# A change to a kernel

A Trainium2 kernel in Tile. Each change is traced through the code before it is run; then its result is given, and at the end why.

## The inputs

From the reference program:

~~~python
kernel_name = 'mk_prb_d1_jaxref_r2_1632b0'
~~~

The reference program's inputs, by name, type and shape:

~~~text
L0_attn_x: float32 [8, 1024, 512]
L0_attn_wq: float32 [512, 16, 32]
L0_attn_wk: float32 [512, 16, 32]
L0_attn_wv: float32 [512, 16, 32]
L0_attn_wo: float32 [512, 512]
L0_attn_omega: float32 [128, 32]
L0_attn_ln1_g: float32 [512]
L0_attn_ln1_b: float32 [512]
L0_attn_w1: float32 [512, 2048]
L0_attn_b1: float32 [2048]
L0_attn_w2: float32 [2048, 512]
L0_attn_b2: float32 [512]
L0_attn_ln2_g: float32 [512]
L0_attn_ln2_b: float32 [512]
L0_ffn_W_r: float32 [512, 512]
L0_ffn_W_k: float32 [512, 512]
L0_ffn_W_v: float32 [512, 512]
L0_ffn_mu_r: float32 [512]
L0_ffn_mu_k: float32 [512]
~~~

## The kernel

This version passes the check below. Lines that stand in the diff are not repeated here, as marked.

~~~python
import math
from contextlib import ExitStack
import concourse.bass as bass
import concourse.tile as tile
from concourse import mybir
from concourse.masks import make_identity
from concourse._compat import with_exitstack
F32 = mybir.dt.float32
F16 = mybir.dt.float16
I32 = mybir.dt.int32
AF = mybir.ActivationFunctionType
ALU = mybir.AluOpType
AX = mybir.AxisListType
PSUM = bass.MemoryType.PSUM
DRAM = bass.MemoryType.DRAM
NB, S, D = 8, 1024, 512
H, HK, M = 16, 32, 128
# ... lines 18 to 23 stand in the diff
SV = 16.0
SU = 16.0
SG = 16.0
SKA = 4.0
KSC = 32.0 ** -0.25
EPSP = 0.375
LNA = math.log(EPSP / (1e-6 * 128.0 ** 0.5))
# ... lines 31 to 36 stand in the diff
    nc = tc.nc
    const = ctx.enter_context(tc.tile_pool(name="const", bufs=1))
    dram = ctx.enter_context(tc.tile_pool(name="dram", bufs=1, space=DRAM))
    ident = const.tile([128, 128], F32)
    make_identity(nc, ident)
    ident16 = const.tile([128, 128], F16)
    nc.vector.tensor_copy(ident16, ident)
    xn_d = [dram.tile([128, D], F32, name=f"xnd{i}") for i in range(NB * 8)]
    at_d = [dram.tile([128, D], F32, name=f"atd{i}") for i in range(NB * 8)]
    ff_d = [dram.tile([128, D], F32, name=f"ffd{i}") for i in range(NB * 8)]
    def split_w(pool, dst_h, dst_l, src, scale=SW, tag="e"):
        st = pool.tile([128, 512], F32, name="wst", tag=tag, bufs=4 if tag == "e" else 3)
# ... lines 49 to 55 stand in the diff
        mv = sm([128, n, 2], "mv")
        for i, t in enumerate(ts):
            st = pool.tile([128, 6], F32, name="bst" + tag, tag="bst" + tag)
            nc.vector.bn_stats(st, t)
            nc.vector.bn_aggr(mv[:, i, :], st)
        v = sm([128, n], "va")
        nc.vector.tensor_scalar(v, mv[:, :, 1], eps, None, ALU.add)
        y = sm([128, n], "rs")
        yi = y.bitcast(I32)
# ... lines 65 to 86 stand in the diff
        nc.gpsimd.memset(ones16, 1.0)
        o3 = sp.tile([96, 128], F32, tag="e", bufs=4, name="o3")
        nc.sync.dma_start(out=o3, in_=om3)
        omf = sp.tile([96, 128], F16, tag="e", bufs=4, name="omf")
        nc.scalar.activation(omf, o3, AF.Copy, scale=SU)
        oml = sp.tile([96, 128], F16, tag="e", bufs=4, name="oml")
        nc.vector.scalar_tensor_tensor(oml, o3, SU, omf, ALU.mult, ALU.subtract)
        oms = wp.tile([99, 128], F16)
        nc.gpsimd.memset(oms[96:99, :], -SU * SU)
        nc.vector.tensor_copy(oms[0:64, :], omf[0:64, :])
        nc.vector.tensor_copy(oms[64:96, :], oml[64:96, :])
        ee = wp.tile([96, 32], F16)
        nc.vector.memset(ee[64:96, :], 0.0)
        nc.vector.tensor_copy(ee[0:32, :], ident16[0:32, 0:32])
        nc.vector.tensor_copy(ee[32:64, :], ident16[32:64, 32:64])
        mur = wp.tile([128, 4], F32)
        nc.sync.dma_start(out=mur, in_=mu_r)
        muk = wp.tile([128, 4], F32)
        nc.sync.dma_start(out=muk, in_=mu_k)
        W = {}
# ... lines 107 to 118 stand in the diff
        kst = {}
        qst = {}
        kvp = {}
        kvz = {}
        ots = {}
        def L(b, j):
# ... lines 125 to 158 stand in the diff
                for a, w in ((0, 0), (0, 1), (1, 0)):
                    nc.tensor.matmul(
                        ps, sel_s(stat[a], c), sel_m(mov[w], c), start=(n == 0), stop=(n == 11)
                    )
# ... lines 163 to 174 stand in the diff
            nc.vector.scalar_tensor_tensor(v[:, :, 33:65], p3, sc, v[:, :, 0:32], ALU.mult, ALU.subtract)
        def proj_a(kind, b, u):
            blk, g = divmod(u, NG)
# ... lines 178 to 190 stand in the diff
            ud = stk[kind, b, u]
            sk = st([99, 4, BLK], F16, "sk" + kind, 3 if kind == "q" else 2)
            for r, z in ((0, 0), (32, 1), (64, 0)):
                nc.sync.dma_start(
                    out=sk[r:r + 32, :, :], in_=ud[:, z, :].rearrange("(j k) t -> k j t", j=4)
                )
            stk[kind, b, u] = sk
        def half_sq(kind, sk):
            ub = ptr.tile([128, 4, 4, 32], F32, name="ub", tag="tr")
            for t in range(4):
                for h in range(4):
                    nc.tensor.matmul(
                        ub[:, t, h, :], sk[0:96, h, t * 128:(t + 1) * 128], ee, start=True, stop=True
                    )
            sqs = st([128, 16, 32], F32, "e", 4)
            nc.scalar.activation(sqs, ub.rearrange("p t h k -> p (t h) k"), AF.Square, scale=1.0 / SU)
            sq = st([128, 16], F32, "sq")
            nc.vector.tensor_reduce(sq, sqs, AX.X, ALU.add)
            return sq
        def proj_tok(sk, t):
            pj = ppj.tile([128, 4, 128], F32, name="pj", tag="pj")
            for h in range(4):
                nc.tensor.matmul(
                    pj[:, h, :], sk[0:96, h, t * 128:(t + 1) * 128], oms[0:96, :], start=True, stop=True
                )
            return pj
        def KB(b, u):
            sk = stk["k", b, u]
            sq = half_sq("k", sk)
            nsq = st([128, 16], F32, "nsq", 1)
# ... lines 221 to 226 stand in the diff
                bi = st([128, 4], F32, "bik", 4)
                nc.vector.scalar_tensor_tensor(
                    bi, mx, -1.0 / (SU * SU), nsq[:, t * 4:t * 4 + 4], ALU.mult, ALU.add
                )
                e = st([128, 4, 128], F32, "e", 4)
                for h in range(4):
                    nc.scalar.activation(
                        e[:, h, :], pj[:, h, :], AF.Exp, bias=bi[:, h:h + 1], scale=1.0 / (SU * SU)
                    )
                nc.vector.tensor_scalar(e, e, EPSP, None, ALU.add)
                eh = st([128, 4, 128], F16, "ekh", 4)
                if t < KH_ACT:
                    nc.scalar.copy(eh, e)
                else:
                    nc.vector.tensor_copy(eh, e)
                el = st([128, 4, 128], F16, "ekl", 4)
                nc.gpsimd.tensor_tensor(el, e, eh, ALU.subtract)
                kst[b, u].append((eh, el))
        def KC(b, u):
# ... lines 246 to 251 stand in the diff
                    hh = g * 4 + h
                    nc.tensor.matmul(
                        ac[:, h, :], eh[:, h, :], v[:, hh, :], start=(t == 0 and h == 0), stop=False,
                        skip_group_check=True,
                    )
                    nc.tensor.matmul(
                        ac[:, h, 0:33], el[:, h, :], v[:, hh, 0:33], start=False,
                        stop=(t == 3 and h == 3), skip_group_check=True,
                    )
            if blk == 0:
                kp = st([128, 4, 65], F32, f"kvp{g}", 1)
                nc.vector.tensor_copy(kp, ac)
                kvp[b, g] = kp
            else:
                kp = kvp[b, g]
                kt = st([128, 4, 65], F32, "kvt", 1)
                nc.vector.tensor_tensor(kt, kp, ac, ALU.add)
                nc.gpsimd.tensor_tensor(kt[:, :, 0:32], kt[:, :, 0:32], kt[:, :, 33:65], ALU.add)
                z = st([128, 4, 66], F16, f"kvz{g}", 1)
                nc.vector.tensor_scalar(z[:, :, 0:33], kt[:, :, 0:33], SKV, None, ALU.mult)
                kr = st([128, 4, 33], F32, "kvr", 1)
                nc.vector.scalar_tensor_tensor(
# ... lines 274 to 279 stand in the diff
                nc.scalar.activation(ep, sm[:, :, 33:66], AF.Copy, scale=EPSP / L11)
                nc.vector.scalar_tensor_tensor(ep, sm[:, :, 0:33], EPSP, ep, ALU.mult, ALU.add)
                kvz[b, g] = (z, ep)
        def QB(b, u):
            sk = stk["q", b, u]
# ... lines 285 to 290 stand in the diff
            nc.vector.tensor_scalar(c0, mx, 1.0 / (SU * SU), None, ALU.mult)
            c1 = st([128, 4, 4], F32, "c1", 1)
            nc.vector.scalar_tensor_tensor(
                c1, sq.rearrange("p (t h) -> p t h", t=4), 0.5, c0, ALU.mult, ALU.add
            )
            cc = st([128, 4, 3, 4], F16, "cc")
            nc.vector.tensor_copy(cc[:, :, 0, :], c1)
            c2 = st([128, 4, 4], F32, "c2", 1)
# ... lines 299 to 304 stand in the diff
            ct = st([12, BLK], F16, "ct", 1)
            nc.scalar.copy(ct, tp.rearrange("p t k -> p (t k)"))
            cd = dram.tile([12, BLK], F16, name="cd", tag="cd", bufs=4)
            nc.sync.dma_start(out=cd, in_=ct)
            nc.sync.dma_start(out=sk[96:99, :, :], in_=cd.rearrange("(a h) t -> a h t", h=4))
        def QC(b, u):
# ... lines 311 to 317 stand in the diff
                eh = st([128, BLK], F16, "eqh", 6)
                if h < QH_ACT:
                    nc.scalar.copy(eh, e)
                else:
                    nc.vector.tensor_copy(eh, e)
                el = st([128, BLK], F16, "eql", 6)
                nc.gpsimd.tensor_tensor(el, e, eh, ALU.subtract)
                r.append((eh, el))
            qst[b, u] = r
# ... lines 327 to 334 stand in the diff
                    eh, el = qst[b, u][h]
                    nc.tensor.matmul(
                        ac[:, h, :], eh[:, tt], z[:, h, :], start=True, stop=False, skip_group_check=True
                    )
                    nc.tensor.matmul(
                        ac[:, h, 0:33], el[:, tt], z[:, h, 0:33], start=False, stop=True,
                        skip_group_check=True,
                    )
                nm = st([128, 4, 33], F32, "nm", 2)
                nc.vector.scalar_tensor_tensor(nm, ac[:, :, 33:66], 1.0 / L11, ep, ALU.mult, ALU.add)
# ... lines 345 to 374 stand in the diff
        mixd = {}
        kact = {}
# ... lines 377 to 388 stand in the diff
                nc.gpsimd.tensor_tensor(df, xs[:, 1:HB + 1], xs[:, 0:HB], ALU.subtract)
                for nm, mu in (("k", muk), ("r", mur)):
                    xm = st([128, HB], F32, "xm", 2)
                    nc.vector.scalar_tensor_tensor(xm, df, mu[:, c:c + 1], xs[:, 0:HB], ALU.mult, ALU.add)
                    mh, ml = res[nm]
                    nc.scalar.copy(mh[:, c, :], xm)
                    nc.vector.tensor_tensor(ml[:, c, :], xm, mh[:, c, :], ALU.subtract)
            mixd[b, hb] = res
# ... lines 397 to 402 stand in the diff
                    mm3(ps[:, e, :], W["fk"], mixd[b, hb]["k"], lambda t, c: t[:, c, ds], lambda t, c: t[:, c, :])
                kr = st([128, 2, HB], F32, "kr", 1)
                nc.scalar.activation(kr, ps, AF.Relu, scale=SKA ** 0.5 / (SX * SW))
                nc.gpsimd.tensor_tensor(kr, kr, kr, ALU.mult)
                ks = slice(d2 * 2, d2 * 2 + 2)
                nc.scalar.copy(kh[:, ks, :], kr)
                nc.vector.tensor_tensor(kl[:, ks, :], kr, kh[:, ks, :], ALU.subtract)
        def ffn_r(b, j):
            hb, t = divmod(j, 2)
            ps = pmm.tile([128, 512], F32, name="psr", tag="mm")
            tt = slice(t * 128, (t + 1) * 128)
            mm3(ps, mixd[b, hb]["r"], W["fr"], lambda a, c: a[:, c, tt], lambda a, c: a[:, c, :])
            r = st([128, 512], F32, "rsg", 2)
            nc.scalar.activation(r, ps, AF.Tanh, scale=0.5 / (SX * SW))
            rr[b, j] = r
        def ffn_o(b, j):
            hb, t = divmod(j, 2)
            ps = pmm.tile([128, 512], F32, name="psf", tag="mm")
            tt = slice(t * 128, (t + 1) * 128)
            mm3(ps, kact[b, hb], W["fv"], lambda a, c: a[:, c, tt], lambda a, c: a[:, c, :])
            r = rr[b, j]
# ... lines 424 to 498 stand in the diff
                for a, w in ((0, 0), (0, 1), (1, 0)):
                    nc.tensor.matmul(
                        ps, sel_s(stat[a], c), sel_m(mov[w], c), start=(n == 0), stop=(n == 11)
# ... lines 502 to 536 stand in the diff
            gh = st([128, BLK], F16, "gh", 3)
            nc.vector.tensor_scalar(gh, g, SG, None, ALU.mult)
            gl = st([128, BLK], F16, "gl", 3)
            nc.vector.scalar_tensor_tensor(gl, g, SG, gh, ALU.mult, ALU.subtract)
            gel[n, fc] = (gh, gl)
        def mlp2(n, fc):
# ... lines 543 to 549 stand in the diff
                nc.tensor.matmul(a, gh[:, tt], w2l[:, fc, :], start=False, stop=False)
                nc.tensor.matmul(a, gl[:, tt], w2h[:, fc, :], start=False, stop=(fc == 15))
        def fin(n):
            ys = [x1s[n][t][0] for t in range(4)]
            for t in range(4):
                nc.vector.scalar_tensor_tensor(
                    ys[t], accs[n, t], 1.0 / (SG * SW), ys[t], ALU.mult, ALU.add
                )
            for t, (mean, rs) in enumerate(ln_stats(sp, ys, 1e-6, "F")):
                i = n * 4 + t
# ... lines 560 to 568 stand in the diff
                nc.vector.tensor_tensor(y, y, xi, ALU.add)
                nc.sync.dma_start(out=out[i * 128:(i + 1) * 128, :], in_=y)
        for t in range(4):
            pre(0, t)
        for n in range(NBK):
            for fc in range(17):
                if fc < 16:
                    mlp1(n, fc)
                if fc >= 1:
                    mlp2(n, fc - 1)
                if 6 <= fc < 10 and n + 1 < NBK:
                    pre(n + 1, fc - 6)
            fin(n)
_INS = [
    "x", "wq", "wk", "wv", "wo", "om3", "ln1_g", "ln1_b", "w1", "b1", "w2", "b2",
    "ln2_g", "ln2_b", "wr", "wkk", "wvv", "mu_r", "mu_k",
]
def kernel(**inputs):
    import numpy as np
    import concourse.bacc as bacc
    from concourse.bass_utils import run_bass_kernel_spmd
    a = {k: np.asarray(v) for k, v in inputs.items()}
    A = lambda n: a["L0_attn_" + n]
    Fn = lambda n: a["L0_ffn_" + n]
    data = {
        "x": A("x").reshape(NB * S, D),
        "wq": A("wq").reshape(D, D),
        "wk": A("wk").reshape(D, D),
        "wv": A("wv").reshape(D, D),
        "wo": A("wo"),
        "om3": np.concatenate([A("omega").T] * 3, axis=0),
        "ln1_g": A("ln1_g"),
        "ln1_b": A("ln1_b"),
        "w1": A("w1"),
        "b1": A("b1").reshape(16, 128).T,
        "w2": A("w2"),
        "b2": A("b2"),
        "ln2_g": A("ln2_g"),
        "ln2_b": A("ln2_b"),
        "wr": Fn("W_r").T,
        "wkk": Fn("W_k").T,
        "wvv": Fn("W_v").T,
        "mu_r": Fn("mu_r").reshape(4, 128).T,
        "mu_k": Fn("mu_k").reshape(4, 128).T,
    }
    nc = bacc.Bacc("TRN2", target_bir_lowering=False, num_devices=1)
    arrays, args = {}, []
    for name in _INS:
        v = np.ascontiguousarray(data[name])
        arrays[f"in_{name}"] = v
        args.append(
# ... lines 620 to 626 stand in the diff
~~~

## The check

Each version is built for the chip and then run in the instruction-level simulator with its race detector on. The run must end, and the outputs must be finite and agree with the reference within bounds. A version can fail by a data race, a semaphore race, a deadlock, NaN or inf, wrong values, a read of memory that it has not written, or a refusal by the build. The simulator fills memory that was never written with NaN and refuses most reads of bytes that still belong to an earlier tile. Tile gives a tile its slot at its first write; tiles of one tag take their slots in the order in which the code first writes them, while other ready work may be reordered; a deadlock over slots is found when the kernel is built.

## Change 1, to the kernel above

~~~diff
--- before.py
+++ after.py
@@ -18,6 +18,7 @@
 FF = 2048
 NG = 4
 BLK = 512
+XO = 16
 NBK = NB * S // BLK
 SX = 4.0
 SW = 256.0
@@ -31,6 +32,23 @@
 SKV = 2.0 ** -2 / (2.0 ** 15 * SV)
 L11 = 2.0 ** 11
 KH_ACT, QH_ACT = 2, 4
+EARLY = {
+    "v", "skk", "ekh", "ekl", "kvp0", "kvp1", "kvp2", "kvp3", "kvt", "kvr", "xt", "mxk", "bik", "nsq",
+}
+LOW = {"xb", "mhk", "mlk", "mhr", "mlr", "kh", "kl", "rsg", "xs", "df", "xm", "kr", "skq"}
+FD0, FDEF = 56, 8
+LANES = {
+    "L": (0.0, 0.2),
+    "big": (0.0, 0.13),
+    "QB": (0.0, 0.1),
+    "KB": (0.06, 0.17),
+    "QC": (0.5, 0.13),
+    "KC": (0.04, 0.17),
+    "QD": (0.02, 0.17),
+    "QE": (0.5, 0.2),
+    "pl": (0.9, 0.02),
+    "mix": (0.03, 0.17),
+}
 @with_exitstack
 def block_kernel(ctx, tc, x, wq, wk, wv, wo, om3, ln1_g, ln1_b, w1, b1, w2, b2,
                  ln2_g, ln2_b, wr, wkk, wvv, mu_r, mu_k, out):
@@ -49,7 +67,7 @@
         nc.sync.dma_start(out=st, in_=src)
         nc.scalar.activation(dst_h, st, AF.Copy, scale=scale)
         nc.vector.scalar_tensor_tensor(dst_l, st, scale, dst_h, ALU.mult, ALU.subtract)
-    def ln_stats(pool, ts, eps, tag):
+    def ln_stats(pool, ts, eps, tag, scale=1.0):
         n = len(ts)
         def sm(shape, nm, dt=F32):
             return pool.tile(shape, dt, name=nm + tag, tag=nm + tag)
@@ -65,22 +83,50 @@
         nc.vector.tensor_scalar(yi, v.bitcast(I32), 1, None, ALU.logical_shift_right)
         nc.vector.tensor_scalar(yi, yi, -1, 0x5F3759DF, ALU.mult, ALU.add)
         w = sm([128, n], "nw")
-        for _ in range(3):
+        for f in (1.0, 1.0, scale):
             nc.vector.tensor_tensor(w, v, y, ALU.mult)
             nc.vector.tensor_tensor(w, w, y, ALU.mult)
-            nc.vector.tensor_scalar(w, w, -0.5, 1.5, ALU.mult, ALU.add)
+            nc.vector.tensor_scalar(w, w, -0.5 * f, 1.5 * f, ALU.mult, ALU.add)
             nc.vector.tensor_tensor(y, y, w, ALU.mult)
         return [(mv[:, i, 0:1], y[:, i:i + 1]) for i in range(n)]
+    bctx = ctx.enter_context(ExitStack())
+    def load_mlp(pool, w1h, w1l, w2h, w2l):
+        def stage():
+            return pool.tile([128, 512], F32, name="wst", tag="wst", bufs=3)
+        for q in range(4):
+            for c in range(4):
+                stg = stage()
+                nc.sync.dma_start(out=stg, in_=w1[c * 128:(c + 1) * 128, q * 512:(q + 1) * 512])
+                s4 = stg.rearrange("p (f k) -> p f k", f=4)
+                qs = slice(q * 4, q * 4 + 4)
+                nc.scalar.activation(w1h[:, qs, c, :], s4, AF.Copy, scale=SW)
+                nc.vector.scalar_tensor_tensor(
+                    w1l[:, qs, c, :], s4, SW, w1h[:, qs, c, :], ALU.mult, ALU.subtract
+                )
+                yield
+            for fc in range(q * 4, q * 4 + 4):
+                stg = stage()
+                nc.sync.dma_start(out=stg, in_=w2[fc * 128:(fc + 1) * 128, :])
+                nc.scalar.activation(w2h[:, fc, :], stg, AF.Copy, scale=SW)
+                nc.vector.scalar_tensor_tensor(
+                    w2l[:, fc, :], stg, SW, w2h[:, fc, :], ALU.mult, ALU.subtract
+                )
+                yield
     with ExitStack() as actx:
+        early = ExitStack()
+        wL = actx.enter_context(tc.tile_pool(name="wL", bufs=1))
+        spL = actx.enter_context(tc.tile_pool(name="spL", bufs=2))
         wp = actx.enter_context(tc.tile_pool(name="wA", bufs=1))
         sp = actx.enter_context(tc.tile_pool(name="spA", bufs=2))
+        wE = early.enter_context(tc.tile_pool(name="wE", bufs=1, side="right"))
+        spE = early.enter_context(tc.tile_pool(name="spE", bufs=2, side="right"))
+        ptr = actx.enter_context(tc.tile_pool(name="ptr", bufs=2, space=PSUM))
+        ppj = actx.enter_context(tc.tile_pool(name="ppj", bufs=3, space=PSUM))
+        pac = actx.enter_context(tc.tile_pool(name="pac", bufs=1, space=PSUM))
         pmm = actx.enter_context(tc.tile_pool(name="pmm", bufs=2, space=PSUM))
-        ptr = actx.enter_context(tc.tile_pool(name="ptr", bufs=2, space=PSUM))
-        ppj = actx.enter_context(tc.tile_pool(name="ppj", bufs=2, space=PSUM))
-        pac = actx.enter_context(tc.tile_pool(name="pac", bufs=1, space=PSUM))
-        ppt = actx.enter_context(tc.tile_pool(name="ppt", bufs=1, space=PSUM))
         def st(shape, dt, name, bufs=2):
-            return sp.tile(shape, dt, name=name, tag=name, bufs=bufs)
+            pool = spE if name in EARLY else spL if name in LOW else sp
+            return pool.tile(shape, dt, name=name, tag=name, bufs=bufs)
         b15 = wp.tile([128, 1], F32)
         nc.gpsimd.memset(b15, LNA)
         ones16 = wp.tile([128, 128], F16)
@@ -107,12 +153,14 @@
         for nm, src in (
             ("v", wv), ("k", wk), ("q", wq), ("fk", wkk), ("fr", wr), ("fv", wvv), ("o", wo)
         ):
-            wh = wp.tile([128, 4, 512], F16, name="wh" + nm)
-            wl = wp.tile([128, 4, 512], F16, name="wl" + nm)
+            pool = wE if nm in "vkq" else wp if nm == "o" else wL
+            wh = pool.tile([128, 4, 512], F16, name="wh" + nm)
+            wl = pool.tile([128, 4, 512], F16, name="wl" + nm)
             for c in range(4):
                 split_w(sp, wh[:, c, :], wl[:, c, :], src[c * 128:(c + 1) * 128, :])
             W[nm] = (wh, wl)
         xblk = {}
+        xbt = {}
         xst = {}
         vt = {}
         stk = {}
@@ -125,34 +173,34 @@
             blk = j // 4
             i = b * 8 + j
             if j % 4 == 0:
-                xp = (
-                    st([128, 4, BLK + 1], F16, "xh", 2),
-                    st([128, 4, BLK + 1], F16, "xl", 2),
-                )
-                for z in range(2):
-                    if blk == 0:
-                        nc.gpsimd.memset(xp[z][:, :, 0:1], 0.0)
-                    else:
-                        nc.gpsimd.tensor_copy(xp[z][:, :, 0:1], xblk[b, blk - 1][z][:, :, BLK:BLK + 1])
-                xblk[b, blk] = xp
+                xb = st([128, 2, 4, XO + BLK], F16, "xb", 2)
+                if blk == 0:
+                    nc.gpsimd.memset(xb[:, :, :, XO - 1:XO], 0.0)
+                else:
+                    nc.gpsimd.tensor_copy(
+                        xb[:, :, :, XO - 1:XO], xbt[b, blk - 1][:, :, :, XO + BLK - 1:XO + BLK]
+                    )
+                xbt[b, blk] = xb
+                xblk[b, blk] = (xb[:, 0], xb[:, 1])
+            xb = xbt[b, blk]
             if j % 2 == 0:
                 ts = []
                 for k in range(2):
-                    xt = st([128, D], F32, "xt", 3)
+                    xt = st([128, D], F32, "xt", 4)
                     nc.sync.dma_start(out=xt, in_=x[(i + k) * 128:(i + k + 1) * 128, :])
                     ts.append(xt)
-                xst[b, j // 2] = list(zip(ts, ln_stats(sp, ts, 1e-5, "L")))
-            xh, xl = xblk[b, blk]
-            tt = slice((j % 4) * 128 + 1, (j % 4) * 128 + 129)
+                xst[b, j // 2] = list(zip(ts, ln_stats(spE, ts, 1e-5, "L", SX)))
+            tt = slice((j % 4) * 128 + XO, (j % 4) * 128 + XO + 128)
             xt, (mean, rs) = xst[b, j // 2][j % 2]
-            xn = st([128, D], F32, "xn")
+            xn = xt
             nc.vector.tensor_scalar(xn, xt, mean, rs, ALU.subtract, ALU.mult)
             nc.sync.dma_start(out=xn_d[i], in_=xn)
-            tp = ptr.tile([128, 4, 128], F32, name="tpx", tag="tr")
-            for c in range(4):
-                nc.tensor.transpose(tp[:, c, :], xn[:, c * 128:(c + 1) * 128], ident)
-            nc.scalar.activation(xh[:, :, tt], tp, AF.Copy, scale=SX)
-            nc.vector.scalar_tensor_tensor(xl[:, :, tt], tp, SX, xh[:, :, tt], ALU.mult, ALU.subtract)
+            hl = st([128, 2, D], F16, "u2", 3)
+            nc.scalar.copy(hl[:, 0, :], xn)
+            nc.gpsimd.tensor_tensor(hl[:, 1, :], xn, hl[:, 0, :], ALU.subtract)
+            nc.sync.dma_start(
+                out=xb[:, :, :, tt], in_=hl.rearrange("p z (c k) -> p (z c) k", c=4), transpose=True
+            )
         def mm3(ps, stat, mov, sel_s, sel_m):
             n = 0
             for c in range(4):
@@ -163,12 +211,12 @@
                     n += 1
         def V(b, j):
             xp = xblk[b, j // 4]
-            tt = slice((j % 4) * 128 + 1, (j % 4) * 128 + 129)
+            tt = slice((j % 4) * 128 + XO, (j % 4) * 128 + XO + 128)
             ps = pmm.tile([128, 512], F32, name="psv", tag="mm")
             mm3(ps, xp, W["v"], lambda t, c: t[:, c, tt], lambda t, c: t[:, c, :])
             v = st([128, H, 65], F16, "v", 8)
             vt[b, j] = v
-            nc.gpsimd.memset(v[:, :, 32:33], SV)
+            nc.gpsimd.memset(v[:, :, 32:33], 1.0)
             p3 = ps.rearrange("p (h k) -> p h k", h=H)
             sc = SV / (SX * SW)
             nc.scalar.activation(v[:, :, 0:32], p3, AF.Copy, scale=sc)
@@ -178,13 +226,13 @@
             ps = pmm.tile([128, 512], F32, name="psu", tag="mm")
             gs = slice(g * 128, (g + 1) * 128)
             mm3(
-                ps, W[kind], xblk[b, blk], lambda t, c: t[:, c, gs], lambda t, c: t[:, c, 1:BLK + 1]
+                ps, W[kind], xblk[b, blk], lambda t, c: t[:, c, gs], lambda t, c: t[:, c, XO:XO + BLK]
             )
             sc = KSC * SU / (SX * SW)
             u2 = st([128, 2, BLK], F16, "u2", 3)
             nc.scalar.activation(u2[:, 0, :], ps, AF.Copy, scale=sc)
             nc.vector.scalar_tensor_tensor(u2[:, 1, :], ps, sc, u2[:, 0, :], ALU.mult, ALU.subtract)
-            ud = dram.tile([128, 2, BLK], F16, name="ud", tag="ud" + kind, bufs=6)
+            ud = dram.tile([128, 2, BLK], F16, name="ud", tag="ud" + kind, bufs=8)
             nc.sync.dma_start(out=ud, in_=u2)
             stk[kind, b, u] = ud
         def proj_l(kind, b, u):
@@ -221,6 +269,7 @@
             nc.vector.tensor_scalar(nsq, sq, -0.5, LNA, ALU.mult, ALU.add)
             kst[b, u] = []
             for t in range(4):
+                yield
                 pj = proj_tok(sk, t)
                 mx = st([128, 4], F32, "mxk", 4)
                 nc.vector.tensor_reduce(mx, pj, AX.X, ALU.max)
@@ -246,6 +295,8 @@
             blk, g = divmod(u, NG)
             ac = pac.tile([128, 4, 65], F32, name="ackv", tag="ac")
             for t in range(4):
+                if t:
+                    yield
                 eh, el = kst[b, u][t]
                 v = vt[b, blk * 4 + t]
                 for h in range(4):
@@ -274,6 +325,11 @@
                     kr, kt[:, :, 0:33], SKV, z[:, :, 0:33], ALU.mult, ALU.subtract
                 )
                 nc.vector.tensor_scalar(z[:, :, 33:66], kr, L11, None, ALU.mult)
+                kvz[b, g] = z
+        def KD(b, u):
+            blk, g = divmod(u, NG)
+            if blk == 1:
+                z = kvz[b, g]
                 sm = pac.tile([128, 4, 66], F32, name="acs", tag="ac")
                 nc.tensor.matmul(sm, ones16, z, start=True, stop=True)
                 ep = st([128, 4, 33], F32, f"eps{g}", 1)
@@ -285,6 +341,7 @@
             sq = half_sq("q", sk)
             mx = st([128, 4, 4], F32, "mxq")
             for t in range(4):
+                yield
                 pj = proj_tok(sk, t)
                 nc.vector.tensor_reduce(mx[:, t, :], pj, AX.X, ALU.max)
             c0 = st([128, 4, 4], F32, "c0", 1)
@@ -299,6 +356,7 @@
             nc.vector.tensor_tensor(c2, c1, cc[:, :, 0, :], ALU.subtract)
             nc.vector.tensor_copy(cc[:, :, 1, :], c2)
             nc.vector.tensor_tensor(cc[:, :, 2, :], c2, cc[:, :, 1, :], ALU.subtract)
+            yield
             tp = ptr.tile([12, 4, 128], F16, name="tpc", tag="tr")
             for t in range(4):
                 nc.tensor.transpose(tp[:, t, :], cc[:, t, :, :].rearrange("p a h -> p (a h)"), ident16)
@@ -311,7 +369,9 @@
             sk = stk["q", b, u]
             r = []
             for h in range(4):
-                pt = ppt.tile([128, BLK], F32, name="pt", tag="pt")
+                if h:
+                    yield
+                pt = ppj.tile([128, BLK], F32, name="pt", tag="pj")
                 nc.tensor.matmul(pt, oms, sk[:, h, :], start=True, stop=True)
                 e = st([128, BLK], F32, "e", 4)
                 nc.scalar.activation(e, pt, AF.Exp, bias=b15, scale=1.0 / (SU * SU))
@@ -327,8 +387,10 @@
         def QD(b, u):
             blk, g = divmod(u, NG)
             z, ep = kvz[b, g]
-            ots[b, u] = []
-            for t in range(4):
+            ot = ots[b, u] = st([128, 4, 128], F32, "ot", 2)
+            for t in range(4):
+                if t:
+                    yield
                 tt = slice(t * 128, (t + 1) * 128)
                 ac = pac.tile([128, 4, 66], F32, name="acn", tag="ac")
                 for h in range(4):
@@ -345,30 +407,27 @@
                 nc.vector.tensor_tensor(nm, ac[:, :, 0:33], nm, ALU.add)
                 rc = st([128, 4], F32, "rc", 3)
                 nc.vector.reciprocal(rc, nm[:, :, 32:33].rearrange("p h o -> p (h o)"))
-                ot = st([128, 128], F32, "ot", 5)
                 nc.gpsimd.tensor_tensor(
-                    ot.rearrange("p (h k) -> p h k", h=4),
+                    ot[:, t, :].rearrange("p (h k) -> p h k", h=4),
                     nm[:, :, 0:32],
                     rc[:, :, None].to_broadcast([128, 4, 32]),
                     ALU.mult,
                 )
-                ots[b, u].append(ot)
         def QE(b, u):
-            tp = ptr.tile([128, 4, 128], F32, name="tpo", tag="tr")
-            for t in range(4):
-                nc.tensor.transpose(tp[:, t, :], ots[b, u][t], ident)
-            oh = st([128, 4, 128], F16, "oh", 6)
-            nc.scalar.activation(oh, tp, AF.Copy, scale=SV)
-            ol = st([128, 4, 128], F16, "ol", 6)
-            nc.vector.scalar_tensor_tensor(ol, tp, SV, oh, ALU.mult, ALU.subtract)
-            ots[b, u] = (oh, ol)
+            ot = ots[b, u]
+            o2 = st([128, 2, 4, 128], F16, "u2", 3)
+            nc.scalar.copy(o2[:, 0], ot)
+            nc.gpsimd.tensor_tensor(o2[:, 1], ot, o2[:, 0], ALU.subtract)
+            oT = st([128, 2, 4, 128], F16, "oT", 7)
+            nc.sync.dma_start(out=oT, in_=o2.rearrange("p z t k -> p (z t) k"), transpose=True)
+            ots[b, u] = (oT[:, 0], oT[:, 1])
         def O(b, j):
             i = b * 8 + j
             blk, t = divmod(j, 4)
             ps = pmm.tile([128, 512], F32, name="pso", tag="mm")
             o4 = [[ots[b, blk * 4 + c][z] for c in range(4)] for z in range(2)]
             mm3(ps, o4, W["o"], lambda a, c: a[c][:, t, :], lambda t, c: t[:, c, :])
-            so = st([128, D], F32, "so", 2)
+            so = st([128, D], F32, "so", 1)
             nc.scalar.activation(so, ps, AF.Copy, scale=1.0 / (SV * SW))
             nc.sync.dma_start(out=at_d[i], in_=so)
         HB = 256
@@ -377,12 +436,14 @@
         rr = {}
         def mix(b, hb):
             blk, o = divmod(hb, 2)
-            o *= HB
+            o = o * HB + XO - 1
             hh, ll = xblk[b, blk]
             res = {}
             for nm in ("k", "r"):
                 res[nm] = (st([128, 4, HB], F16, "mh" + nm, 1), st([128, 4, HB], F16, "ml" + nm, 1))
             for c in range(4):
+                if c:
+                    yield
                 xs = st([128, HB + 1], F32, "xs", 1)
                 nc.gpsimd.tensor_tensor(xs, hh[:, c, o:o + HB + 1], ll[:, c, o:o + HB + 1], ALU.add)
                 df = st([128, HB], F32, "df", 1)
@@ -397,6 +458,8 @@
         def ffn_k(b, hb):
             kh, kl = kact[b, hb] = (st([128, 4, HB], F16, "kh", 1), st([128, 4, HB], F16, "kl", 1))
             for d2 in range(2):
+                if d2:
+                    yield
                 ps = pmm.tile([128, 2, HB], F32, name="psk", tag="mm")
                 for e in range(2):
                     ds = slice((d2 * 2 + e) * 128, (d2 * 2 + e + 1) * 128)
@@ -424,75 +487,83 @@
             nc.vector.scalar_tensor_tensor(r, r, 1.0, ps, ALU.add, ALU.mult)
             nc.sync.dma_start(out=ff_d[b * 8 + j], in_=r)
         NU = NB * 8
-        for n in range(NU + 17):
-            def run(f, lag, *pre):
+        def chain(*fs):
+            for f in fs:
+                r = f()
+                if r is not None:
+                    yield from r
+                yield
+        def slot(n):
+            def at(f, lag, *pre):
                 if 0 <= n - lag < NU:
                     b, u = divmod(n - lag, 8)
-                    f(*pre, b, u)
-            run(L, 0)
-            run(QB, 8)
-            run(KB, 5)
-            run(V, 3)
-            run(proj_a, 4, "k")
-            run(proj_l, 4, "k")
-            run(proj_a, 4, "q")
-            run(proj_l, 7, "q")
-            run(QC, 9)
-            run(KC, 6)
-            run(QD, 10)
-            run(QE, 11)
+                    return [lambda: f(*pre, b, u)]
+                return []
+            def fat(f, lag):
+                k = n - lag
+                if k >= FD0:
+                    k = max(k - FDEF, FD0) if k >= FD0 + FDEF else NU
+                return [lambda: f(*divmod(k, 8))] if 0 <= k < NU else []
+            big = at(V, 2) + at(proj_a, 4, "k") + at(proj_a, 4, "q")
             if n % 2 == 0:
-                run(lambda b, u: mix(b, u // 2), 4)
-                run(lambda b, u: ffn_k(b, u // 2), 4)
-                run(ffn_r, 4)
+                big += fat(lambda b, u: ffn_k(b, u // 2), 4) + fat(ffn_r, 4) + fat(ffn_r, 3)
             else:
-                run(ffn_r, 4)
-                run(lambda b, u: ffn_o(b, u - 1), 4)
-                run(ffn_o, 4)
-            if (n - 14) % 4 == 0:
-                run(O, 14)
-                run(O, 13)
-            if (n - 15) % 4 == 0:
-                run(O, 13)
-                run(O, 12)
-    with ExitStack() as bctx:
-        wp = bctx.enter_context(tc.tile_pool(name="wB", bufs=1))
-        sp = bctx.enter_context(tc.tile_pool(name="spB", bufs=2))
-        pw1 = bctx.enter_context(tc.tile_pool(name="pw1", bufs=2, space=PSUM))
-        pgm = bctx.enter_context(tc.tile_pool(name="pgm", bufs=2, space=PSUM))
-        pacc = bctx.enter_context(tc.tile_pool(name="pacc", bufs=4, space=PSUM))
+                big += fat(lambda b, u: ffn_o(b, u - 1), 4) + fat(ffn_o, 4)
+                k = (n - 17) % 4
+                big += at(O, 17 + k // 2) + at(O, 16 + k // 2)
+            lanes = [
+                (*LANES["L"], at(L, 0)),
+                (*LANES["big"], big),
+                (*LANES["QB"], at(QB, 10)),
+                (*LANES["KB"], at(KB, 5)),
+                (*LANES["QC"], at(QC, 11)),
+                (*LANES["KC"], at(KC, 6)),
+                (*LANES["QD"], at(KD, 7) + at(QD, 12)),
+                (*LANES["QE"], at(QE, 13)),
+                (*LANES["pl"], at(proj_l, 4, "k") + at(proj_l, 9, "q")),
+            ]
+            if n % 2 == 1:
+                lanes.append((*LANES["mix"], fat(lambda b, u: mix(b, u // 2), 3)))
+            return [[off, k, st, chain(*fs)] for k, (off, st, fs) in enumerate(lanes) if fs]
+        for n in range(NU + 21):
+            if n == NU + 7:
+                early.close()
+                wB = bctx.enter_context(tc.tile_pool(name="wB", bufs=1, side="right"))
+                w1h = wB.tile([128, 16, 4, 128], F16, name="w1h")
+                w1l = wB.tile([128, 16, 4, 128], F16, name="w1l")
+                w2h = wB.tile([128, 16, 512], F16, name="w2h")
+                w2l = wB.tile([128, 16, 512], F16, name="w2l")
+                loads = load_mlp(wB, w1h, w1l, w2h, w2l)
+            if n >= NU + 7:
+                for _ in range(3):
+                    next(loads, None)
+            todo = slot(n)
+            while todo:
+                todo.sort(key=lambda q: q[:2])
+                q = todo[0]
+                try:
+                    next(q[3])
+                    q[0] += q[2]
+                except StopIteration:
+                    todo.pop(0)
+        for _ in loads:
+            pass
+    with ExitStack() as bctx2:
+        sp = bctx2.enter_context(tc.tile_pool(name="spB", bufs=2, reuse_waits="tile"))
+        pw1 = bctx2.enter_context(tc.tile_pool(name="pw1", bufs=2, space=PSUM, reuse_waits="tile"))
         def st(shape, dt, name, bufs=2):
             return sp.tile(shape, dt, name=name, tag=name, bufs=bufs)
         def bvec(src, name):
-            t = wp.tile([128, D], F32, name=name)
+            t = sp.tile([128, D], F32, name=name, tag=name, bufs=1)
             nc.sync.dma_start(out=t, in_=src[None, :].to_broadcast([128, D]))
             return t
-        b1t = wp.tile([128, 16], F32)
+        b1t = sp.tile([128, 16], F32, name="b1t", tag="b1t", bufs=1)
         nc.sync.dma_start(out=b1t, in_=b1)
         g1 = bvec(ln1_g, "g1")
         be1 = bvec(ln1_b, "be1")
         bb2 = bvec(b2, "bb2")
         g2 = bvec(ln2_g, "g2")
         be2 = bvec(ln2_b, "be2")
-        w1h = wp.tile([128, 16, 4, 128], F16, name="w1h")
-        w1l = wp.tile([128, 16, 4, 128], F16, name="w1l")
-        w2h = wp.tile([128, 16, 512], F16, name="w2h")
-        w2l = wp.tile([128, 16, 512], F16, name="w2l")
-        for q in range(4):
-            for c in range(4):
-                f = lambda t: t[:, q * 4:(q + 1) * 4, c, :]
-                stg = sp.tile([128, 4, 128], F32, name="wst", tag="g", bufs=3)
-                nc.sync.dma_start(
-                    out=stg,
-                    in_=w1[c * 128:(c + 1) * 128, q * 512:(q + 1) * 512].rearrange(
-                        "p (f k) -> p f k", f=4
-                    ),
-                )
-                nc.scalar.activation(f(w1h), stg, AF.Copy, scale=SW)
-                nc.vector.scalar_tensor_tensor(f(w1l), stg, SW, f(w1h), ALU.mult, ALU.subtract)
-            for k in range(4):
-                fc = q * 4 + k
-                split_w(sp, w2h[:, fc, :], w2l[:, fc, :], w2[fc * 128:(fc + 1) * 128, :], tag="g")
         def mm3(ps, stat, mov, sel_s, sel_m):
             n = 0
             for c in range(4):
@@ -502,35 +573,37 @@
                     )
                     n += 1
         x1T = {}
+        x1b = {}
         x1s = {}
         def pre(n, t):
             if t == 0:
-                x1T[n] = (st([128, 4, BLK], F16, "x1h"), st([128, 4, BLK], F16, "x1l"))
+                x1b[n] = st([128, 2, 4, BLK], F16, "x1b")
+                x1T[n] = (x1b[n][:, 0], x1b[n][:, 1])
                 ts = []
                 for k in range(4):
                     s = st([128, 512], F32, "x1", 8)
                     nc.sync.dma_start(out=s, in_=at_d[n * 4 + k])
                     xn = st([128, 512], F32, "xnr", 3)
                     nc.sync.dma_start(out=xn, in_=xn_d[n * 4 + k])
-                    nc.gpsimd.tensor_tensor(s, s, xn, ALU.add)
+                    nc.vector.scalar_tensor_tensor(s, xn, 1.0 / SX, s, ALU.mult, ALU.add)
                     ts.append(s)
                 x1s[n] = list(zip(ts, ln_stats(sp, ts, 1e-6, "P")))
-            xh, xl = x1T[n]
             tt = slice(t * 128, (t + 1) * 128)
             x1, (mean, rs) = x1s[n][t]
             nc.vector.tensor_scalar(x1, x1, mean, rs, ALU.subtract, ALU.mult)
             nc.gpsimd.tensor_tensor(x1, x1, g1, ALU.mult)
             nc.gpsimd.tensor_tensor(x1, x1, be1, ALU.add)
-            tp = pgm.tile([128, 4, 128], F32, name="tpp", tag="gm")
-            for c in range(4):
-                nc.tensor.transpose(tp[:, c, :], x1[:, c * 128:(c + 1) * 128], ident)
-            nc.scalar.activation(xh[:, :, tt], tp, AF.Copy, scale=SX)
-            nc.vector.scalar_tensor_tensor(xl[:, :, tt], tp, SX, xh[:, :, tt], ALU.mult, ALU.subtract)
+            hl = st([128, 2, D], F16, "hl", 2)
+            nc.scalar.activation(hl[:, 0, :], x1, AF.Copy, scale=SX)
+            nc.vector.scalar_tensor_tensor(hl[:, 1, :], x1, SX, hl[:, 0, :], ALU.mult, ALU.subtract)
+            nc.sync.dma_start(
+                out=x1b[n][:, :, :, tt], in_=hl.rearrange("p z (c k) -> p (z c) k", c=4), transpose=True
+            )
             nc.gpsimd.tensor_tensor(x1, x1, bb2, ALU.add)
         gel = {}
         accs = {}
         def mlp1(n, fc):
-            ps = pw1.tile([128, BLK], F32, name="psw1", tag="w1")
+            ps = pw1.tile([128, BLK], F32, name="psw1", tag="w1", bufs=4)
             mm3(ps, (w1h, w1l), x1T[n], lambda a, c: a[:, fc, c, :], lambda a, c: a[:, c, :])
             g = st([128, BLK], F32, "g", 3)
             nc.scalar.activation(g, ps, AF.Gelu, scale=1.0 / (SX * SW), bias=b1t[:, fc:fc + 1])
@@ -543,7 +616,7 @@
             gh, gl = gel[n, fc]
             for t in range(4):
                 if fc == 0:
-                    accs[n, t] = pacc.tile([128, 512], F32, name="acc", tag="acc")
+                    accs[n, t] = pw1.tile([128, 512], F32, name="acc", tag="acc", bufs=4)
                 a = accs[n, t]
                 tt = slice(t * 128, (t + 1) * 128)
                 nc.tensor.matmul(a, gh[:, tt], w2h[:, fc, :], start=(fc == 0), stop=False)
@@ -560,9 +633,9 @@
                 y = ys[t]
                 nc.vector.tensor_scalar(y, y, mean, rs, ALU.subtract, ALU.mult)
                 nc.gpsimd.tensor_tensor(y, y, g2, ALU.mult)
-                f = st([128, 512], F32, "f", 3)
+                f = st([128, 512], F32, "f", 2)
                 nc.sync.dma_start(out=f, in_=ff_d[i])
-                xi = st([128, 512], F32, "xi", 3)
+                xi = st([128, 512], F32, "xi", 2)
                 nc.sync.dma_start(out=xi, in_=x[i * 128:(i + 1) * 128, :])
                 nc.gpsimd.tensor_tensor(xi, xi, be2, ALU.add)
                 nc.vector.scalar_tensor_tensor(xi, f, 0.5 / (SKA * SW), xi, ALU.mult, ALU.add)
@@ -620,7 +693,7 @@
             nc.dram_tensor(f"in_{name}", v.shape, mybir.dt.from_np(v.dtype), kind="ExternalInput").ap()
         )
     args.append(nc.dram_tensor("out_0", (NB * S, D), F32, kind="ExternalOutput").ap())
-    with tile.TileContext(nc) as tc:
+    with tile.TileContext(nc, schedule_with_timeline_sim=True) as tc:
         block_kernel(tc, *args)
     r = run_bass_kernel_spmd(nc, [arrays], core_ids=[0])
     return r.results[0]["out_0"].reshape(NB, S, D)
~~~

### Trace

Step 1. The hunks, in order.
- Constants: `XO = 16`, the name sets EARLY and LOW, `FD0, FDEF = 56, 8`, LANES.
- `ln_stats`: the last Newton factor is multiplied by `scale`.
- `load_mlp`: a generator that fills w1h..w2l through tag "wst".
- Pools: wL, spL, wA, spA on the left; wE, spE on the right. PSUM: ptr 2, ppj 3, pac 1, pmm 2. ppt is gone.
- L: one xb tile, xn in place in xt, hl under tag "u2", transposing DMA into xb.
- V: the ones column is 1.0, not SV. "ud" bufs is 8.
- KB, KC, QB, QC, QD, mix, ffn_k become generators. KD is split from KC. pt moves to tag "pj".
- QD/QE: one ot tile, o2 under "u2", oT bufs 7 by transposing DMA. "so" bufs is 1.
- Main loop: lanes, new lags, range NU+21, the early pools closed at NU+7, wB opened.
- Second phase: spB, pw1 with tags w1 and acc (4 each), 1/SX on xn, transposing DMA into x1b.
- `schedule_with_timeline_sim=True`.

Step 2. Scales. `ln_stats(spE, ts, 1e-5, "L", SX)` makes xn equal SX times the normalised row, so hl needs no scale, and xn_d holds SX times as much. `pre` undoes it with `nc.vector.scalar_tensor_tensor(s, xn, 1.0 / SX, s, ALU.mult, ALU.add)`. In V the numerators carry SV and the denominator column is 1.0, so ot holds SV times the attention. QE then copies without SV, and O divides by SV*SW. The scales balance.

Step 3. Transposing DMA operands. hl is F16, 128 partitions, issued from nc.sync, destination SBUF. The Trainium skill's DMA page asks for a 2-byte dtype, HWDGE, a multiple of 16 partitions and 32-byte alignment. The destination starts at column 16 + 128*(j%4), byte 32 + 256*(j%4). A row is 528*2 = 1056 = 33*32 bytes. Aligned. Every transpose is issued from sync, so there is one stream.

Step 4. Token -1. Column XO-1 = 15 is zeroed for blk 0, and otherwise copied from column 527 of the previous block. mix starts at `o * HB + XO - 1`: 15..271 for o=0, 271..527 for o=1. In range.

Step 5. SBUF bytes, tiles rounded to 32.
- Left: const 768; wL 24576; spL 16896+8192+4096+4096+1056+1024+2048+2048+12288 = 51744; wA about 8864; spA about 54304. Sum 140256.
- Right: wE 24576; spE 16640 (v), 8192 (skk), 8192 (ekh, ekl), 4224 (kvp), 1056, 544, 8192 (xt), 320 (mxk, bik, nsq), 320 (statistics). Sum 72256.

Total 212512 against about 212,800. It fits by about 300 bytes. wB needs 65536 + 6144 = 71680, less than 72256. PSUM is 8 banks in each phase.

Step 6. Does anything use the early pools after `early.close()` at n = 71? The last KC is at n = 69 (lag 6), KB at 68, proj_a at 67. KD at 70 uses z and ones16, both in spA/wA. Closed by the lags.

Step 7. Slots held across yields.
- ekh (4): at slot n, KC(u-1) runs body t at 0.04+0.17t, and KB(u) writes eh t at 0.06+0.17(t+1). Each release precedes the need.
- eqh (6): QC(u) writes h0 at 0.50, h1 at 0.63, h2 at 0.76. QD(u-1) reads last at 0.70 (KD takes 0.02). Four old plus two new make six.
- pac (1): ackv is written at 0.04 and read out at 0.55, while QD's acn is asked for at 0.19. acn waits for ackv. KC's bodies t=1..3 need only kst and vt from earlier slots, so they are ready work and can go ahead. No cycle.
- xb (2): block m is allocated at n=4m; block m-2 is last read by proj_a at 4m-1.
- v (8): j=4m+8 is written at n=4m+10; KC last reads v[4m] at 4m+9.

Step 8. `fat`. For n-lag in 56..63 it gives nothing; for 64..71 it gives 56..63. Parity is kept because FDEF is 8. At n=68, ffn_r gets 56 (lag 4) and 57 (lag 3); mix(56) ran at n=67. Every index is visited once.

Step 9. Does O visit every index? The removed code ran lags 14 and 13 at n=14 (j=0, 1), then lags 13 and 12 at n=15 (j=2, 3). The new lines, at odd n, are `k = (n - 17) % 4` and `big += at(O, 17 + k // 2) + at(O, 16 + k // 2)`.
- n=17: k=0, lags 17 and 16, j=0 and 1.
- n=19: k=2, k//2=1, lags 18 and 17, j=1 and 2.
- n=21: k=0, j=4 and 5.
- n=23: k=2, lags 18 and 17, j=5 and 6.
- n=49: k=0, indices 32 and 33. n=51: indices 33 and 34.
- n=77: k=0, indices 60 and 61. n=79: k=2, indices 61 and 62. n=81: 64 is past NU and 65 too.

So indices 1 mod 4 run twice and indices 3 mod 4 never run. Index 3 would need lag 16 at n=19, and the code uses 18 and 17. Even n adds no O.

Step 10. Consequence. The only printed writer of at_d is O: `nc.sync.dma_start(out=at_d[i], in_=so)` with i = b*8+j. at_d[3], at_d[7], ..., at_d[63] therefore get no write: 16 of 64 tiles. In the second phase `pre(0, 0)` runs `nc.sync.dma_start(out=s, in_=at_d[n * 4 + k])` for k = 0..3, and at k=3 reads at_d[3]. It is a DRAM tile with no first write, hence no slot and no data. Were the read let through, NaN would enter `s` and then the output.

Step 11. Remaining places. oT (7): at n=19, u=0..3 plus 4..6 are live, seven; u=7 comes at n=20, after the last O of block 0 at n=19. The 32 yields of load_mlp are consumed by three per slot from n=71 to 84. Neither matters beside Step 10.

Step 12. Weighing. The missing O for j = 3 mod 4 is certain on every schedule. Scales, slots, lags and space close, the space only by a small margin. The first fault expected is a read of at_d[3], memory never written. Less likely, it would be reported as NaN, or by the builder as a refusal over a tile with no writer.

Verdict before the run: it reads memory that it has not written, or goes out of bounds (chance of passing: 3 in 100).

### Result

The version produced NaN or inf.

~~~text
NonfiniteError: atd3_134 has 65536 nan elements, 100%
~~~

## Trying a fix

Steps 9 and 10 already found this fault: `atd3_134` is the tile at_d[3], whose `O` never runs, and its 65536 elements are all of 128 × 512. The message says NaN where Step 12 preferred a read of unwritten memory. The repair must give index 3 lag 16 at n=19.

~~~diff
--- before.py
+++ after.py
@@ -510,6 +510,5 @@
             else:
                 big += fat(lambda b, u: ffn_o(b, u - 1), 4) + fat(ffn_o, 4)
-                k = (n - 17) % 4
-                big += at(O, 17 + k // 2) + at(O, 16 + k // 2)
+                big += at(O, 17) + at(O, 16)
             lanes = [
                 (*LANES["L"], at(L, 0)),
~~~

Every odd n from 17 to 79 now runs indices n-17 and n-16, so 0 to 63 each run once, inside the loop's range NU+21. QE(3) at n=16 and QE(7) at n=20 precede O at n=17 and n=21. Block 0's oT is last read at n=19, so seven slots still suffice. The remaining risk is a second fault hidden by the NaN, or the tight space; the built version already fitted. Chance of passing: 88 in 100.

The patched version passed the check.

The pass bears out the cause and the patch cures it: the two fixed lags give each of the 64 indices to `O` once. The patched version was not run on a chip. No order is added, and the change's lanes, pools and transposing DMAs stay; the patch gives up only the varying lag. Even slots still run no `O`, as the change intended, and the printed code shows no other place to mend.

## Why change 1 failed

The deciding rule comes from the loop: each `O` slot must advance two indices. Before, the slots came in pairs, n and n+1, and lags one smaller in the second made two new indices. Now they are two slots apart, so the lag must stay constant; `k // 2` raised it by one and lost an index. By the code a chip would be harmed too: whatever lies in DRAM would be added in place of the missing rows (not run).

The trace in hindsight. Step 9 decided it by running n=17, 19, 49, 77 and 79; its indices recount correctly, as do Step 10's 16 of 64 tiles. Step 10 is false in "hence no slot and no data": the message counts elements in the tile, so it had storage, filled with NaN. Step 12 ranked a refused read ahead of NaN; the report was NaN. Step 11's range is loose: three per slot use up the 32 yields of load_mlp at n=81, not n=84, which does no harm. The byte sums of Step 5 recount to 140256 and 72256. The failing run reached the simulator and the patched version passed, which settles the space, slot, scale and transpose doubts of Steps 2 to 8 and 11 for the check only.

To carry over. When a rescheduled loop picks a stage's index from the slot number, list the indices over a full period and confirm that none is left out before the stage that reads its tiles.
